# Transformer block with rotary causal attention and a top-two mixture of experts

A Trainium2 kernel in Tile, and a series of changes to it. Each change is traced through the code, then its result is given.

The kernel normalises 2048 tokens in four groups of 512, projects them for eight pairs of heads, and runs causal attention with split high and low operands on TensorE, adding each output projection into `xacc`. A second normalisation and a router in `second` pick two experts per token, and indirect DMAs scatter the token rows into the DRAM buffer `xs`, ordered by expert. The expert loop then loads 128-row tiles from `xs` and passes them through five staggered stages, with each tile's expert number held in a register. The first `NFULL` tiles are loaded before the last group is routed, because they are full without it; a shared expert and the weighted expert outputs are added at the end. Tracked dependencies between tiles and slot releases within each tag order the engines, and declared groups of disjoint DRAM rows drop order that is not needed.

## The inputs

The reference program's inputs, by name, type and shape:

~~~text
L0_attn_x: float32 [8, 256, 256]
L0_attn_wq: float32 [256, 16, 128]
L0_attn_wk: float32 [256, 16, 128]
L0_attn_wv: float32 [256, 16, 128]
L0_attn_wo: float32 [16, 128, 256]
L0_ffn_gate_w: float32 [8, 256]
L0_ffn_w1: float32 [8, 256, 176]
L0_ffn_w3: float32 [8, 256, 176]
L0_ffn_w2: float32 [8, 176, 256]
L0_ffn_sw1: float32 [256, 352]
L0_ffn_sw3: float32 [256, 352]
L0_ffn_sw2: float32 [352, 256]
~~~

## The kernel

This version passes the check below.

~~~python
import math
from contextlib import ExitStack, nullcontext
import concourse.bass as bass
import concourse.tile as tile
from concourse import mybir
from concourse.masks import make_identity
from concourse._compat import with_exitstack
F16 = mybir.dt.float16
F32 = mybir.dt.float32
FR = mybir.dt.float32r
BF = mybir.dt.bfloat16
I32 = mybir.dt.int32
U32 = mybir.dt.uint32
AF = mybir.ActivationFunctionType
ALU = mybir.AluOpType
PSUM = bass.MemoryType.PSUM
P = 128
D = 256
ROW = D + 2
B = 8
S = 256
NH = 16
NT = B * S
NBLK = NT // P
NPAIR = NH // 2
EPS = 1e-5
QS = 32.0
VS = 32.0
PS_ = 1024.0
OS = 32.0
WS = 1024.0
NEG = -1e30
class Attn:
    def __init__(self, ctx, tc, x, wpk, rope):
        nc = self.nc = tc.nc
        self.tc = tc
        self.x, self.wpk = x, wpk
        cp = self.cp = ctx.enter_context(tc.tile_pool(name="cp", bufs=1))
        self.sm = ctx.enter_context(tc.tile_pool(name="sm", bufs=2))
        self.wq = ctx.enter_context(tc.tile_pool(name="wq", bufs=2, side="right"))
        self.pj = tc.alloc_tile_pool(name="pj", bufs=2, side="right", reuse_waits="tile")
        self.wk = tc.alloc_tile_pool(name="at", bufs=2, reuse_waits="tile")
        self.dp = ctx.enter_context(tc.tile_pool(name="dr", bufs=1, space=bass.MemoryType.DRAM))
        self.ps = ctx.enter_context(tc.tile_pool(name="ps", bufs=2, space=PSUM))
        self.pp = tc.alloc_tile_pool(name="pp", bufs=PJB, space=PSUM, reuse_waits="tile")
        self.xacc = cp.tile([P, NBLK, D], F32, tag="xacc", name="xacc")
        self.ident = cp.tile([P, P], F32, tag="ident", name="ident")
        make_identity(nc, self.ident)
        self.rope = self.pj.tile([P, 3, S], F32, tag="rope", name="rope", bufs=1)
        self.mask = self.wk.tile([P, 2 * P], BF, tag="mask", name="mask", bufs=1)
        nc.gpsimd.memset(self.mask, 0.0)
        nc.gpsimd.affine_select(
            out=self.mask[:, P:], in_=self.mask[:, P:], pattern=[[-1, P]], compare_op=ALU.is_ge, fill=NEG, base=0,
            channel_multiplier=1,
        )
        xv = x.rearrange("(n p) d -> p n d", p=P)
        for p in range(4):
            nc.sync.dma_start(out=self.xacc[:, 4 * p : 4 * p + 4, :], in_=xv[:, 4 * p : 4 * p + 4, :])
            if p == 0:
                self.load_w(0)
        nc.scalar.dma_start(out=self.rope, in_=rope)
        self.pow_ = cp.tile([P, 4], F32, tag="pow", name="pow_")
        nc.gpsimd.memset(self.pow_, -0.5)
        self.xT = [None] * 4
        self.proj_done = False
    def norm(self, p, rows=None):
        nc, sm = self.nc, self.sm
        mv = sm.tile([P, 4, 2], F32, tag="mv", name=f"mv{p}")
        xb = self.xacc[:, 4 * p : 4 * p + 4, :]
        for j in range(4):
            st = sm.tile([P, 6], F32, tag="st", name=f"st{p}_{j}")
            nc.vector.bn_stats(out=st, in_=xb[:, j, :])
            nc.vector.bn_aggr(out=mv[:, j, :], in_=st)
            if j % 2:
                yield
        va = sm.tile([P, 4], F32, tag="va", name=f"va{p}")
        nc.vector.tensor_scalar(va, mv[:, :, 1], EPS, None, ALU.add)
        r = sm.tile([P, 4], F32, tag="rs", name=f"rs{p}")
        nc.gpsimd.tensor_tensor(r, va, self.pow_, ALU.pow)
        t = sm.tile([P, 4], F32, tag="rt", name=f"rt{p}")
        nc.vector.tensor_tensor(t, r, va, ALU.mult)
        nc.vector.scalar_tensor_tensor(t, t, -0.5, r, ALU.mult, ALU.mult)
        nc.vector.scalar_tensor_tensor(r, t, 1.5, r, ALU.add, ALU.mult)
        if rows is None:
            xn = sm.tile([P, 4, ROW], F32, tag="xn", name=f"xn{p}", bufs=4)
        else:
            xn = rows
        yield
        for j in range(4):
            nc.vector.tensor_scalar(
                xn[:, j, 0:D], xb[:, j, :], mv[:, j, 0:1], r[:, j : j + 1], ALU.subtract, ALU.mult
            )
            if j % 2:
                yield
        xh = self.cp.tile([P, 2, 512], FR, tag="xh", name=f"xh{p}", bufs=4)
        xl = self.cp.tile([P, 2, 512], FR, tag="xl", name=f"xl{p}", bufs=4)
        for c in range(2):
            pt = self.bank(None if rows is None else p, [P, 512], f"xt{p}_{c}")
            for j in range(4):
                nc.tensor.transpose(pt[:, j * P : (j + 1) * P], xn[:, j, c * P : (c + 1) * P], self.ident)
            nc.scalar.copy(out=xh[:, c, :], in_=pt)
            nc.vector.tensor_tensor(xl[:, c, :], pt, xh[:, c, :].bitcast(F32), ALU.subtract)
            yield
        self.xT[p] = (xh, xl)
    def bank(self, p, shape, name):
        if p is None:
            return self.pp.tile(shape, F32, tag="proj", name=name)
        if p == 3:
            return self.ps.tile(shape, F32, tag="s", name=name, bufs=SB)
        if BANK == "pw":
            return self.ps.tile(shape, F32, tag="pw", name=name, bufs=PWB)
        if self.proj_done:
            return self.pp.tile(shape, F32, tag="xt", name=name, bufs=1)
        return self.pp.tile(shape, F32, tag="proj", name=name)
    def load_w(self, hp):
        nc = self.nc
        self.wst = self.pj.tile([P, 2048], F32, tag="wst", name=f"wst{hp}", bufs=1)
        nc.sync.dma_start(out=self.wst, in_=self.wpk[hp])
    def split(self, hi, lo, src, eng=None):
        nc = self.nc
        nc.scalar.copy(out=hi, in_=src)
        (eng or nc.gpsimd).tensor_tensor(lo, src, hi.bitcast(F32), ALU.subtract)
    def split_w(self, hp):
        nc = self.nc
        w = self.wq.tile([P, 2, 1536], FR, tag="w", name=f"w{hp}")
        o = self.wk.tile([P, 2, 512], F16, tag="wo", name=f"wo{hp}", bufs=WOB)
        for c in range(3):
            sl = slice(512 * c, 512 * c + 512)
            self.split(w[:, 0, sl], w[:, 1, sl], self.wst[:, sl])
        nc.scalar.activation(o[:, 0, :], self.wst[:, 1536:], AF.Copy, scale=WS)
        nc.vector.scalar_tensor_tensor(o[:, 1, :], self.wst[:, 1536:], WS, o[:, 0, :], ALU.mult, ALU.subtract)
        self.w[hp], self.o[hp] = w, o
    def proj(self, hp, p, ch):
        nc, wk, ps = self.nc, self.wk, self.ps
        xh, xl = self.xT[p]
        if ch == 0:
            self.units[hp, p] = u = {"w": self.w[hp], "o": self.o[hp]}
            u["ri"] = self.pj.tile([P, 2, 2, 2, 512], F16, tag="ri", name=f"ri{hp}_{p}", bufs=1)
        u = self.units[hp, p]
        wh, wl = u["w"][:, 0, :], u["w"][:, 1, :]
        if ch < 4:
            t, m = divmod(ch, 2)
            ri = u["ri"]
            if m == 0:
                u["xy"] = self.pj.tile([P, 4, 512], F32, tag="xy", name=f"xy{hp}_{p}_{t}", bufs=2)
            xy = u["xy"]
            pp = self.pp.tile([P, 512], F32, tag="proj", name=f"pp{hp}_{p}_{t}{m}")
            o = t * 256 + m * 128
            i = 0
            for c in range(2):
                for a, b in ((wh, xh), (wh, xl), (wl, xh)):
                    nc.tensor.matmul(
                        pp, a[:, c * 768 + o : c * 768 + o + 128], b[:, c, :], start=i == 0, stop=i == 5
                    )
                    i += 1
            def rot(eng, dst, src, tab):
                k = dst.shape[1]
                eng.tensor_tensor(
                    dst.rearrange("p a (b s) -> p a b s", b=2),
                    src.rearrange("p (a b s) -> p a b s", a=1, b=2).broadcast_to([P, k, 2, S]),
                    tab.rearrange("p a (b s) -> p a b s", b=1).broadcast_to([P, k, 2, S]),
                    ALU.mult,
                )
            if m == 0:
                rot(nc.vector, xy[:, 0:4:3, :], pp, self.rope[:, 0:2, :])
            elif (OFF if hp < 6 or (2 * p + hp - 6) < OFFN else OFF2)[t] == 0:
                rot(nc.vector, xy[:, 1:3, :], pp, self.rope[:, 0:3:2, :])
            else:
                off = (OFF if hp < 6 or (2 * p + hp - 6) < OFFN else OFF2)[t]
                p2 = self.pj.tile([P, 512], F32, tag="p2", name=f"p2{hp}_{p}_{t}", bufs=1)
                nc.scalar.copy(out=p2, in_=pp)
                if off == 1:
                    rot(nc.vector, xy[:, 1:2, :], pp, self.rope[:, 0:1, :])
                    rot(nc.gpsimd, xy[:, 2:3, :], p2, self.rope[:, 2:3, :])
                else:
                    rot(nc.gpsimd, xy[:, 1:3, :], p2, self.rope[:, 0:3:2, :])
            if m == 1:
                r = self.pj.tile([P, 2, 512], F32, tag="r", name=f"r{hp}_{p}_{t}", bufs=2)
                nc.gpsimd.tensor_tensor(r, xy[:, 0:2, :], xy[:, 2:4, :], ALU.add)
                nc.scalar.copy(out=ri[:, :, t, 0, :], in_=r)
                nc.gpsimd.tensor_tensor(ri[:, :, t, 1, :], r, ri[:, :, t, 0, :], ALU.subtract)
            if ch == 3:
                u["qk"] = []
                for h in range(2):
                    d = wk.tile([P, 2, 2, 512], F16, tag="qk", name=f"qk{hp}_{p}_{h}", bufs=4)
                    for m in range(2):
                        nc.sync.dma_start(out=d[64 * m : 64 * m + 64], in_=ri[64 * h : 64 * h + 64, m])
                    u["qk"].append(d)
            return
        g = ch - 4
        if g == 0:
            u["vh"] = wk.tile([P, 4, D], F16, tag="vh", name=f"vh{hp}_{p}")
            u["vl"] = wk.tile([P, 4, D], F16, tag="vl", name=f"vl{hp}_{p}")
        vh, vl = u["vh"], u["vl"]
        pv = self.pp.tile([P, 2, D], F32, tag="proj", name=f"pv{hp}_{p}_{g}")
        for j in range(2):
            tb = 2 * g + j
            i = 0
            for c in range(2):
                for a, b in ((xh, wh), (xh, wl), (xl, wh)):
                    nc.tensor.matmul(
                        pv[:, j, :],
                        a[:, c, tb * P : tb * P + P],
                        b[:, c * 768 + 512 : c * 768 + 768],
                        start=i == 0,
                        stop=i == 5,
                    )
                    i += 1
        nc.scalar.activation(vh[:, 2 * g : 2 * g + 2, :], pv, AF.Copy, scale=VS)
        nc.vector.scalar_tensor_tensor(
            vl[:, 2 * g : 2 * g + 2, :], pv, VS, vh[:, 2 * g : 2 * g + 2, :], ALU.mult, ALU.subtract
        )
    QB = ((0, 128), (128, 384))
    def scores(self, u, n, k):
        nc, wk, ps = self.nc, self.wk, self.ps
        sc = -1.0 / math.sqrt(128.0) / (QS * QS)
        h, b = divmod(k, 2)
        d = u["qk"][h]
        s = ps.tile([P, 384], F32, tag="s", name=f"s{n}", bufs=SB)
        o = b * S
        for q, (lo, hi) in enumerate(self.QB):
            for i, (x, y) in enumerate(((0, 0), (0, 1), (1, 0))):
                nc.tensor.matmul(
                    s[:, lo:hi],
                    d[:, 0, x, o + q * P : o + q * P + P],
                    d[:, 1, y, o : o + hi - lo],
                    start=i == 0,
                    stop=i == 2,
                )
        l = wk.tile([P, 384], F32, tag="l", name=f"l{n}", bufs=LB)
        mx = wk.tile([P, 2], F32, tag="mx", name=f"mx{n}", bufs=4)
        sm = wk.tile([P, 2], F32, tag="sm", name=f"sm{n}", bufs=4)
        rs = wk.tile([P, 2], F32, tag="rc", name=f"rc{n}", bufs=4)
        for q, (lo, hi) in enumerate(self.QB):
            nc.vector.tensor_tensor_reduce(
                l[:, lo:hi], s[:, lo:hi], self.mask[:, 256 - (hi - lo) :], sc, 3e38, ALU.add, ALU.min,
                mx[:, q : q + 1],
            )
        for q, (lo, hi) in enumerate(self.QB):
            nc.scalar.activation(
                l[:, lo:hi], l[:, lo:hi], AF.Exp, bias=mx[:, q : q + 1], scale=-1.0,
                accum_out=sm[:, q : q + 1],
            )
        nc.vector.reciprocal(rs, sm)
        nc.vector.tensor_scalar(rs, rs, PS_, None, ALU.mult)
        t = wk.tile([P, 2, 384], F16, tag="t", name=f"t{n}", bufs=TB)
        for q, (lo, hi) in enumerate(self.QB):
            r = rs[:, q : q + 1]
            nc.scalar.activation(t[:, 0, lo:hi], l[:, lo:hi], AF.Copy, scale=r)
            nc.vector.scalar_tensor_tensor(t[:, 1, lo:hi], l[:, lo:hi], r, t[:, 0, lo:hi], ALU.mult, ALU.subtract)
        tt = wk.tile([P, 2, 384], F16, tag="tt", name=f"tt{n}", bufs=TTB)
        nc.sync.dma_start_transpose(
            out=tt.rearrange("p a (b q) -> p (a b) q", b=3), in_=t.rearrange("p a k -> p (a k)")
        )
        u["t", k] = tt[:, 0, :], tt[:, 1, :]
    def values(self, u, n, k):
        nc, wk, ps = self.nc, self.wk, self.ps
        h, b = divmod(k, 2)
        if b == 0:
            u["po"] = ps.tile([P, 2, S], F32, tag="po", name=f"po{n}", bufs=POB)
        if k == 0:
            u["oh"] = wk.tile([P, 2, 512], F16, tag="oh", name=f"oh{n}", bufs=OHB)
            u["ol"] = wk.tile([P, 2, 512], F16, tag="ol", name=f"ol{n}", bufs=OHB)
        po, (th, tl), vh, vl = u["po"], u["t", k], u["vh"], u["vl"]
        hs = slice(h * P, h * P + P)
        i = 0
        blk = ((0, 0, 256, 0), (1, 256, 384, 128))
        for x, y, bl in ((vh, th, blk), (vl, th, blk), (vh, tl, blk)):
            for kb, lo, hi, q in bl:
                nc.tensor.matmul(
                    po[:, b, q:256], x[:, 2 * b + kb, hs], y[:, lo:hi], start=i == 0, stop=i == 5,
                )
                i += 1
        if b == 1:
            pf = po.rearrange("p b s -> p (b s)")
            oh, ol = u["oh"][:, h, :], u["ol"][:, h, :]
            nc.scalar.activation(oh, pf, AF.Copy, scale=OS / (VS * PS_))
            nc.vector.scalar_tensor_tensor(ol, pf, OS / (VS * PS_), oh, ALU.mult, ALU.subtract)
    def outproj(self, us, n, p, g):
        nc, ps = self.nc, self.ps
        pw = ps.tile([P, 2, D], F32, tag="pw", name=f"pw{n}{g}", bufs=PWB)
        for j in range(2):
            tb = 2 * g + j
            ops = [
                (a[:, h, tb * P : tb * P + P], u["o"][:, w, h * 256 : h * 256 + 256])
                for u in us
                for a, w in ((u["oh"], 0), (u["oh"], 1), (u["ol"], 0))
                for h in range(2)
            ]
            for i, (a, b) in enumerate(ops):
                nc.tensor.matmul(pw[:, j, :], a, b, start=i == 0, stop=i == len(ops) - 1)
        xs = self.xacc[:, 4 * p + 2 * g : 4 * p + 2 * g + 2, :]
        nc.vector.scalar_tensor_tensor(xs, pw, 1.0 / (OS * WS), xs, ALU.mult, ALU.add)
    def run(self):
        self.units = {}
        self.w, self.o = {}, {}
        uk = [(hp, p) for hq in range(0, NPAIR, 2) for p in range(4) for hp in (hq, hq + 1)]
        chunks = [(i, c) for i in range(len(uk)) for c in range(6)]
        ci = 0
        def nextchunk():
            nonlocal ci
            if ci >= len(chunks):
                return
            i, c = chunks[ci]
            hp, p = uk[i]
            ci += 1
            if c == 0:
                if p == 0:
                    self.split_w(hp)
                    if hp + 1 < NPAIR:
                        self.load_w(hp + 1)
                if i + 1 == len(uk):
                    self.last_unit()
                if hp == 0:
                    list(self.norm(p))
            self.proj(hp, p, c)
            if ci == len(chunks):
                self.pj.release()
                self.pp.release()
                self.proj_done = True
                self.after_proj()
        for _ in range(LEAD):
            nextchunk()
        def stage(i, name, k):
            if not 0 <= i < len(uk):
                return
            hp, p = uk[i]
            u = self.units[hp, p]
            n = f"{hp}_{p}_{k}"
            if name == "A":
                self.scores(u, n, k)
            elif name == "C":
                self.values(u, n, k)
            else:
                j, i = i, i - 1 + i % 2
                if i > 0:
                    if j == i if i >= len(uk) - EARLY else j - i == k:
                        us = [self.units[uk[i - 1]], self.units[uk[i]]]
                        self.outproj(us, n, uk[i][1], k)
        slots = SLOTS
        todo, bg = [], 0
        for i in range(len(uk) + 1):
            for sl in slots:
                for d, name, k in sl:
                    if i + d < len(uk):
                        stage(i + d, name, k)
                nextchunk()
                bg += BG
                while bg >= 1:
                    bg -= 1
                    with self.tc.high_priority(offset=HP):
                        if todo and next(todo[0], self) is self:
                            todo.pop(0)
            for n in range(len(uk) - 8, len(uk) - 2):
                if n % 2 and i == n + (1 if n >= len(uk) - EARLY else 2):
                    todo.append(self.second(uk[n][1]))
        self.wk.release()
        with self.tc.high_priority(offset=HP):
            for g in todo:
                list(g)
    def last_unit(self):
        pass
    def after_proj(self):
        pass
    def second(self, p):
        yield
def _slots(text):
    return [[(-w.count("-"), w[0], int(w[1])) for w in sl.split()] for sl in text.split("|")]
SLOTS = _slots("C1- A0|C2- A1|C3- A2|A3|W0- C0|W1-")
LEAD = 10
BG = .5
EARLY = 2
HP, HP3 = 500, 1000
WOB, OHB = 4, 3
SAB = 1
FPOOL = 1, 4
BANK = "proj"
TAIL = 3
W2V = 16
W13V = 0
YA, AA = 2, 0
XB = 16
LB, TB, TTB = 3, 2, 4
POB, PWB, PJB, SB = 1, 1, 4, 2
OFF = 1, 0
OFF2, OFFN = (2, 0), 4
E = 8
FF = 176
FH = 88
STR = NT + P
PADROW = E * STR
NTILE = 39
NFULL = 16
NCST = 2 * E + E * E + NBLK + NTILE
BIG = 1 << 20
def tc_after(tc, l, i):
    return tc.issue_after(l[i]) if i < len(l) else nullcontext()
class Block(Attn):
    def __init__(self, ctx, tc, x, wpk, rope, cst, gT, w13, w2, sw13, sw2, out):
        super().__init__(ctx, tc, x, wpk, rope)
        nc, cp = self.nc, self.cp
        self.gT, self.w13, self.w2, self.sw13, self.sw2, self.out = gT, w13, w2, sw13, sw2, out
        dp = self.dp
        self.xs = dp.tile([PADROW + P, ROW], F32, tag="xs", name="xs")
        self.y = dp.tile([NT, 2, D], F32, tag="y", name="y")
        self.cst = cp.tile([P, NCST], F32, tag="cst", name="cst")
        nc.scalar.dma_start(out=self.cst, in_=cst)
        self.ones = cp.tile([P, P], F16, tag="ones", name="ones")
        nc.gpsimd.memset(self.ones, 1.0)
        self.tri = cp.tile([P, P], F16, tag="tri", name="tri")
        nc.gpsimd.affine_select(
            out=self.tri, in_=self.ones, pattern=[[1, P]], compare_op=ALU.is_gt, fill=0.0, base=0, channel_multiplier=-1
        )
        c = 2 * E + E * E
        self.c_e, self.c_row, self.c_tri = self.cst[:, 0:E], self.cst[:, E : 2 * E], self.cst[:, 2 * E : c]
        self.c_tok, self.c_tile = self.cst[:, c : c + NBLK], self.cst[:, c + NBLK :]
        pad = self.pj.tile([P, ROW], F32, tag="r", name="pad", padded_shape=[P, 1024])
        nc.gpsimd.memset(pad, 0.0)
        nc.gpsimd.memset(pad[:, D : D + 1], float(BIG))
        self.pad = dp.tile([P, ROW], F32, tag="padd", name="padd")
        nc.scalar.dma_start(out=self.pad, in_=pad)
        nc.scalar.dma_start(out=self.xs[PADROW : PADROW + P], in_=pad)
        self.carry = cp.tile([P, 1, E], F16, tag="carry", name="carry")
        nc.vector.tensor_scalar(self.carry[:, 0, :], self.c_row, 1.0 / P, None, ALU.mult)
        gst = cp.tile([P, 2, E], F32, tag="gst", name="gst")
        nc.scalar.dma_start(out=gst, in_=gT)
        self.g = cp.tile([P, 2, 2, E], FR, tag="g", name="g")
        self.split(self.g[:, :, 0, :], self.g[:, :, 1, :], gst)
        self.rows = [None] * 4
        self.gw = [None] * 4
        self.pe_ins, self.sp_ins, self.regs = [], [], [None, None]
        self.si_ins = []
        self.tabs = []
    def last_unit(self):
        nc = self.nc
        s13 = self.wq.tile([P, 2, 2, 4 * FF], FR, tag="w", name="s13", padded_shape=[P, 2, 2, 768])
        self.s13h, self.s13l = s13[:, 0], s13[:, 1]
        st = self.pj.tile([P, 2, 4 * FF], F32, tag="wst", name="st13", bufs=1, padded_shape=[P, 2, 1024])
        nc.sync.dma_start(out=st, in_=self.sw13)
        self.split(self.s13h, self.s13l, st)
    def after_proj(self):
        tc = self.tc
        self.mw = tc.alloc_tile_pool(name="mw", bufs=2, side="right", reuse_waits="tile")
        self.pp = tc.alloc_tile_pool(name="mp", bufs=2, space=PSUM, reuse_waits="tile")
    def wide_weights(self):
        nc, mw = self.nc, self.mw
        s2 = self.wq.tile([P, 2, 3, 512], FR, tag="w", name="s2")
        self.s2h, self.s2l = s2[:, 0, :, 0:D], s2[:, 1, :, 0:D]
        ah, al = [[s2[:, x, c, D:] for c in range(3)] for x in range(2)]
        a0 = mw.tile([P, 2, 256], FR, tag="sa0", name="sa0", bufs=1)
        self.sa = (ah, al), ([a0[:, 0]] + ah[1:], [a0[:, 1]] + al[1:])
        for c, n in ((0, P), (1, P), (2, 96)):
            st = mw.tile([n, D], F32, tag="st", name=f"st2{c}", bufs=3, padded_shape=[P, 2 * FF])
            nc.sync.dma_start(out=st, in_=self.sw2[c * P : c * P + n])
            self.split(self.s2h[:n, c, :], self.s2l[:n, c, :], st)
        self.w13h = mw.tile([P, 2, E, 2 * FF], FR, tag="w13h", name="w13h", bufs=1)
        self.w13l = mw.tile([P, 2, E, 2 * FF], FR, tag="w13l", name="w13l", bufs=1)
        for e in range(E):
            for c in range(2):
                st = mw.tile([P, 2 * FF], F32, tag="st", name=f"st{e}{c}", bufs=3)
                nc.sync.dma_start(out=st, in_=self.w13[e, :, c, :])
                self.split(self.w13h[:, c, e, :], self.w13l[:, c, e, :], st, nc.vector if (2 * e + c) % 16 < W13V else None)
    def second(self, p):
        rows = self.rows[p] = self.sm.tile([P, 4, ROW], F32, tag="xn", name=f"rows{p}", bufs=4)
        self.nc.gpsimd.tensor_copy(rows[:, :, D], self.c_tok[:, 4 * p : 4 * p + 4])
        yield from self.norm(p, rows)
        yield from self.route(p)
    def scatter(self, p, si):
        nc, tc = self.nc, self.tc
        for k in range(2):
            for j in range(4):
                ins = nc.gpsimd.indirect_dma_start(
                    out=self.xs,
                    out_offset=bass.IndirectOffsetOnAxis(ap=si[:, 4 * k + j : 4 * k + j + 1], axis=0),
                    in_=self.rows[p][:, j, :],
                    in_offset=None,
                )
                self.disjoint(ins.ins, p)
                if j % 2:
                    yield
    def disjoint(self, ins, p):
        self.tc.declare_no_dep(ins, group="rows", reason="disjoint rows")
        if p == 3:
            self.tc.declare_no_dep(ins, group="full", reason="full tiles of the earlier groups")
        self.tc.add_to_no_dep_group("rows", ins)
    def fills(self, pc):
        nc, tc, sm = self.nc, self.tc, self.sm
        i0 = sm.tile([1, E], I32, tag="i0", name="i0", bufs=1)
        nc.vector.tensor_copy(i0, pc[0:1, :])
        for e in range(E):
            if e % 4 == 0:
                rows = nc.values_load_multi_w_load_instructions(
                    i0[0:1, e : e + 4], engines=[nc.sync.engine], min_val=0, max_val=(E - 1) * STR + NT,
                    skip_runtime_bounds_check_because="an expert has at most NT rows",
                )[1]
            ins = nc.sync.dma_start(out=self.xs[bass.ds(rows[e % 4], P), :], in_=self.pad)
            self.disjoint(ins.ins, 3)
    def route(self, p):
        nc, sm, ps = self.nc, self.sm, self.ps
        xh, xl = self.xT[p]
        pg = self.bank(p, [P, 4, 2, E], f"pg{p}")
        for j in range(4):
            i = 0
            for c in range(2):
                for a in (xh, xl):
                    nc.tensor.matmul(
                        pg[:, j], a[:, c, j * P : (j + 1) * P], self.g[:, c], start=i == 0, stop=i == 3
                    )
                    i += 1
        lg = sm.tile([P, 4, E], F32, tag="lg", name=f"lg{p}")
        nc.vector.tensor_reduce(lg, pg.rearrange("p j h e -> p j e h"), mybir.AxisListType.X, ALU.add)
        yield
        mx = sm.tile([P, 4, E], F32, tag="gmx", name=f"gmx{p}")
        ix = sm.tile([P, 4, E], U32, tag="gix", name=f"gix{p}")
        for j in range(4):
            nc.vector.max(out=mx[:, j, :], in_=lg[:, j, :])
            nc.vector.max_index(out=ix[:, j, :], in_max=mx[:, j, :], in_values=lg[:, j, :])
        oh = sm.tile([P, 2, 4, E], F16, tag="goh", name=f"goh{p}")
        nc.vector.tensor_tensor(
            oh,
            ix[:, :, 0:2].rearrange("p j (k o) -> p k j o", o=1).broadcast_to([P, 2, 4, E]),
            self.c_e.rearrange("p (k j e) -> p k j e", k=1, j=1).broadcast_to([P, 2, 4, E]),
            ALU.is_equal,
        )
        yield
        pr = self.bank(p, [P, 1, 4, E], f"pr{p}")
        nc.tensor.matmul(pr[:, 0], self.ones, self.carry.broadcast_to([P, 4, E]), start=True, stop=False)
        for k in range(2):
            nc.tensor.matmul(pr[:, 0], self.tri, oh[:, k], start=False, stop=False)
            for j in range(1, 4):
                nc.tensor.matmul(
                    pr[:, 0, j:, :], self.ones, oh[:, k, 0 : 4 - j, :], start=False, stop=k == 1 and j == 3
                )
        th = sm.tile([P, 4, 1], F32, tag="gth", name=f"gth{p}")
        nc.vector.tensor_tensor(th, mx[:, :, 0:1], mx[:, :, 1:2], ALU.subtract)
        nc.scalar.activation(th, th, AF.Tanh, scale=0.5)
        yield
        so = sm.tile([P, 2, 4, E], F32, tag="gso", name=f"gso{p}")
        nc.vector.tensor_tensor(so, oh, pr.broadcast_to([P, 2, 4, E]), ALU.mult)
        si = sm.tile([P, 8], U32, tag="gsi", name=f"gsi{p}", bufs=4)
        sf = sm.tile([P, 8], F32, tag="gsf", name=f"gsf{p}")
        nc.vector.tensor_reduce(sf, so.rearrange("p k j e -> p (k j) e"), mybir.AxisListType.X, ALU.add)
        nc.vector.tensor_copy(si, sf)
        nc.vector.tensor_copy(self.rows[p][:, :, D + 1 : ROW], ix[:, :, 0:1])
        gw = self.gw[p] = self.cp.tile([P, 2, 4], F32, tag=f"gw{p}", name=f"gw{p}")
        for k in range(2):
            nc.vector.tensor_scalar(gw[:, k, :], th[:, :, 0], 0.5 - k, 0.5, ALU.mult, ALU.add)
        cs = sm.tile([P, 4, E], F16, tag="gcs", name=f"gcs{p}")
        nc.vector.tensor_tensor(cs, oh[:, 0], oh[:, 1], ALU.add)
        nc.vector.tensor_tensor(cs[:, 0:2], cs[:, 0:2], cs[:, 2:4], ALU.add)
        nc.vector.tensor_tensor(self.carry, self.carry, cs[:, 0:1], ALU.add)
        nc.vector.tensor_tensor(self.carry, self.carry, cs[:, 1:2], ALU.add)
        yield
        yield from self.scatter(p, si)
    def counts(self, name):
        pc = self.ps.tile([P, E], F32, tag="s", name=name, bufs=SB)
        self.nc.tensor.matmul(pc, self.ones, self.carry[:, 0, :], start=True, stop=True)
        return pc
    def spread(self, name, n, nt, w, tiles):
        nc, mx = self.nc, self.mx
        cu = mx.tile([P, E, E], F32, tag="cu", name="cu" + name, bufs=1)
        nc.vector.tensor_tensor(
            cu, nt.broadcast_to([P, E, E]), self.c_tri.rearrange("p (a b) -> p a b", a=E), ALU.mult
        )
        ce = mx.tile([P, 1, E], F32, tag="ce", name="ce" + name, bufs=1)
        nc.vector.tensor_reduce(ce[:, 0, :], cu, mybir.AxisListType.X, ALU.add)
        ge = mx.tile([P, 2, n, E], F32, tag="ge", name="ge" + name, bufs=1)
        nc.vector.tensor_tensor(
            ge[:, 0], ce.broadcast_to([P, n, E]),
            tiles.rearrange("p (j o) -> p j o", o=1).broadcast_to([P, n, E]), ALU.is_le,
        )
        nc.vector.tensor_tensor(ge[:, 1], ge[:, 0], w.broadcast_to([P, n, E]), ALU.mult)
        te = mx.tile([P, 2, n], F32, tag="te" + name, name="te" + name, bufs=1)
        nc.vector.tensor_reduce(te, ge, mybir.AxisListType.X, ALU.add)
        return ce, te
    def table(self, name, n, te, first):
        nc, mx, cp = self.nc, self.mx, self.cp
        t = mx.tile([1, 3, n], F32, tag="tr", name="tr" + name, bufs=1)
        nc.vector.tensor_tensor(t[:, 2, :], first, te[0:1, 1, :], ALU.subtract)
        nc.vector.tensor_scalar(t[:, 2, :], t[:, 2, :], float(P), None, ALU.mult)
        nc.vector.scalar_tensor_tensor(t[:, 0, :], te[0:1, 0, :], float(STR), t[:, 2, :], ALU.mult, ALU.add)
        nc.vector.tensor_scalar(t[:, 0, :], t[:, 0, :], float(PADROW), None, ALU.min)
        nc.vector.tensor_scalar(t[:, 1, :], te[0:1, 0, :], float(E - 1), None, ALU.min)
        tab = cp.tile([1, 2, n], I32, tag="tab" + name, name="tab" + name)
        nc.vector.tensor_copy(tab, t[:, 0:2, :])
        self.tabs.append((tab, te[:, 0, :], n))
    def tables_full(self):
        nc, mx = self.nc, self.mx
        pc = self.counts("pca")
        i1 = mx.tile([P, E], I32, tag="i1", name="i1a", bufs=1)
        nf = mx.tile([P, 1, E], F32, tag="nf", name="nf", bufs=1)
        nc.vector.tensor_tensor(i1, pc, self.c_row, ALU.subtract)
        nc.vector.tensor_single_scalar(i1, i1, 7, op=ALU.logical_shift_right)
        nc.vector.tensor_copy(nf[:, 0, :], i1)
        tiles = self.c_tile[:, 0:NFULL]
        ce, te = self.spread("a", NFULL, nf, nf, tiles)
        self.table("a", NFULL, te, tiles[0:1])
        a = self.na = mx.tile([P, E + 1], F32, tag="na", name="na", bufs=1)
        nc.vector.memset(a[:, E:], 0.0)
        nc.vector.tensor_tensor(a[:, 0:E], nf[:, 0, :], ce[:, 0, :], ALU.subtract)
        nc.vector.tensor_scalar(a[:, 0:E], a[:, 0:E], float(NFULL), 0.0, ALU.add, ALU.max)
        nc.vector.tensor_tensor(a[:, 0:E], a[:, 0:E], nf[:, 0, :], ALU.min)
    def tables_rest(self):
        nc, mx = self.nc, self.mx
        pc = self.counts("pcb")
        self.fills(pc)
        i1 = mx.tile([P, E], I32, tag="i1", name="i1b", bufs=1)
        nt = mx.tile([P, 2, 1, E], F32, tag="nt", name="nt", bufs=1)
        nc.vector.scalar_tensor_tensor(i1, pc, 127.0, self.c_row, ALU.add, ALU.subtract)
        nc.vector.tensor_single_scalar(i1, i1, 7, op=ALU.logical_shift_right)
        nc.vector.tensor_copy(nt[:, 1, 0, :], i1)
        a, n = self.na, NTILE - NFULL
        nc.vector.tensor_tensor(nt[:, 0, 0, :], nt[:, 1, 0, :], a[:, 0:E], ALU.subtract)
        nc.vector.tensor_tensor(nt[:, 1, 0, :], nt[:, 1, 0, :], a[:, 1:], ALU.subtract)
        _, te = self.spread("b", n, nt[:, 0], nt[:, 1], self.c_tile[:, 0:n])
        first = mx.tile([1, n], F32, tag="fi", name="fi", bufs=1)
        nc.vector.tensor_scalar(first, self.c_tile[0:1, 0:n], a[0:1, 0:1], None, ALU.add)
        self.table("b", n, te, first)
    def entry(self, eng, kind, i, seq, back):
        b = i >= NFULL
        tab, _, n = self.tabs[b]
        j = i - NFULL * b
        if j % 4 == 0:
            with self.behind(seq, i - back):
                self.regs[kind] = self.nc.values_load_multi_w_load_instructions(
                    tab[:, kind, j : min(j + 4, n)],
                    engines=[eng],
                    min_val=0,
                    max_val=(PADROW, E - 1)[kind],
                    skip_runtime_bounds_check_because="the table is clamped to these bounds",
                )[1]
        return self.regs[kind][j % 4]
    def behind(self, seq, i):
        return self.tc.issue_after(seq[i]) if i >= 0 else nullcontext()
    def expert_weights(self):
        nc, mx = self.nc, self.mx
        self.w2h = mx.tile([FH, 2, E, D], FR, tag="w2h", name="w2h", bufs=1)
        self.w2l = mx.tile([FH, 2, E, D], FR, tag="w2l", name="w2l", bufs=1)
        for e in range(E):
            for c in range(2):
                st = self.mw.tile([FH, D], F32, tag="st", name=f"stb{e}{c}", bufs=3, padded_shape=[P, 2 * FF])
                nc.sync.dma_start(out=st, in_=self.w2[e, :, c, :])
                self.split(self.w2h[:, c, e, :], self.w2l[:, c, e, :], st, nc.vector if (2 * e + c) % 16 < W2V else None)
    def expert(self, i, stage):
        nc, mx, ps = self.nc, self.mx, self.ps
        if stage == 0:
            self.tile[i] = u = {}
            x = u["x"] = mx.tile([P, ROW], F32, tag="x", name=f"x{i}", bufs=XB)
            row = self.entry(nc.sync.engine, 0, i, self.sp_ins, 3)
            ins = nc.sync.dma_start(out=x, in_=self.xs[bass.ds(row, P), :]).ins
            self.sp_ins.append(ins)
            if i < NFULL:
                self.tc.add_to_no_dep_group("full", ins)
            b = i >= NFULL
            te = self.tabs[b][1][:, i - NFULL * b : i - NFULL * b + 1]
            u["id"] = mx.tile([P, 1], U32, tag="id", name=f"id{i}", bufs=24)
            nc.vector.scalar_tensor_tensor(
                u["id"], x[:, D + 1 : D + 2], te, x[:, D : D + 1], ALU.not_equal, ALU.add
            )
            return
        u = self.tile[i]
        x = u["x"]
        if stage == 1:
            xt = self.xb[:, i % 2]
            for c in range(2):
                nc.tensor.transpose(xt[:, c, :], x[:, c * P : (c + 1) * P], self.ident)
            xh = u["xh"] = mx.tile([P, 2, P], FR, tag="xh", name=f"exh{i}", bufs=2)
            xl = u["xl"] = mx.tile([P, 2, P], FR, tag="xl", name=f"exl{i}", bufs=2)
            nc.scalar.copy(out=xh, in_=xt)
            nc.vector.tensor_tensor(xl, xt, xh.bitcast(F32), ALU.subtract)
        elif stage == 2:
            xh, xl = u["xh"], u["xl"]
            u["e"] = self.entry(nc.tensor.engine, 1, i, self.pe_ins, 3)
            if i % 3 < 2:
                hg = ps.tile([P, 2 * FF], F32, tag="s", name=f"hg{i}", bufs=SB)
            else:
                hg = self.pp.tile([P, 2 * FF], F32, tag="hg", name=f"hg{i}", bufs=1)
            k = 0
            for a, b in ((xh, self.w13h), (xh, self.w13l), (xl, self.w13h)):
                for c in range(2):
                    w = b[:, c].rearrange("p e f -> p (e f)")
                    ins = nc.tensor.matmul(hg, a[:, c, :], w[:, bass.ds(u["e"] * (2 * FF), 2 * FF)], start=k == 0, stop=k == 5)
                    k += 1
            self.pe_ins.append(ins.ins)
            si = u["si"] = mx.tile([P, FF], F32, tag="si", name=f"si{i}", bufs=3)
            self.si_ins.append(nc.scalar.activation(si, hg[:, 0:FF], AF.Silu).ins)
            nc.vector.tensor_tensor(si, si, hg[:, FF:], ALU.mult)
        elif stage == 3:
            at = ps.tile([FH, 2, P], F32, tag="po", name=f"eat{i}", bufs=1)
            for c in range(2):
                nc.tensor.transpose(at[:, c, :], u["si"][:, c * FH : (c + 1) * FH], self.ident)
            ah = u["ah"] = mx.tile([FH, 2, P], FR, tag="ah", name=f"eah{i}", bufs=2)
            al = u["al"] = mx.tile([FH, 2, P], FR, tag="al", name=f"eal{i}", bufs=2)
            with tc_after(self.tc, self.si_ins, i + AA):
                nc.scalar.copy(out=ah, in_=at)
            nc.vector.tensor_tensor(al, at, ah.bitcast(F32), ALU.subtract)
        else:
            ah, al = u["ah"], u["al"]
            py = ps.tile([P, D], F32, tag="pw", name=f"py{i}", bufs=1)
            k = 0
            for a, b in ((ah, self.w2h), (ah, self.w2l), (al, self.w2h)):
                for c in range(2):
                    w = b[:, c].rearrange("p e f -> p (e f)")
                    nc.tensor.matmul(py, a[:, c, :], w[:, bass.ds(u["e"] * D, D)], start=k == 0, stop=k == 5)
                    k += 1
            yo = mx.tile([P, D], F32, tag="yo", name=f"yo{i}", bufs=2)
            with tc_after(self.tc, self.si_ins, i + YA):
                nc.scalar.copy(out=yo, in_=py)
            ins = nc.gpsimd.indirect_dma_start(
                out=self.y.rearrange("t k d -> (t k) d"),
                out_offset=bass.IndirectOffsetOnAxis(ap=u["id"], axis=0),
                in_=yo,
                in_offset=None,
                bounds_check=2 * NT - 1,
                oob_is_err=False,
            )
            self.tc.declare_no_dep(ins.ins, group="y", reason="disjoint rows")
            self.tc.add_to_no_dep_group("y", ins.ins)
    def shared(self, u, m):
        nc, mw, ps = self.nc, self.mw, self.ps
        p, g = divmod(u, 2)
        xh, xl = self.xT[p]
        ah, al = self.sa[u % 2]
        if m < 3:
            o, n = ((0, P), (P, P), (2 * P, 96))[m]
            q = self.pp.tile([P, 2, 256], F32, tag="sh", name=f"sp{p}{g}_{m}")
            for t in range(2):
                i = 0
                for c in range(2):
                    for a, b in ((self.s13h, xh), (self.s13h, xl), (self.s13l, xh)):
                        nc.tensor.matmul(
                            q[:n, t, :],
                            a[:, c, t * 2 * FF + o : t * 2 * FF + o + n],
                            b[:, c, 256 * g : 256 * g + 256],
                            start=i == 0,
                            stop=i == 5,
                        )
                        i += 1
            a = mw.tile([P, 256], F32, tag="sa", name=f"sa{p}{g}_{m}", bufs=SAB)
            nc.scalar.activation(a[:n], q[:n, 0, :], AF.Silu)
            nc.vector.tensor_tensor(a[:n], a[:n], q[:n, 1, :], ALU.mult)
            nc.scalar.copy(out=ah[m][:n], in_=a[:n])
            nc.vector.tensor_tensor(al[m][:n], a[:n], ah[m][:n].bitcast(F32), ALU.subtract)
            return
        po = self.pp.tile([P, 2, D], F32, tag="sh", name=f"sy{p}{g}")
        for j in range(2):
            i = 0
            for a, b in ((ah, self.s2h), (ah, self.s2l), (al, self.s2h)):
                for m, n in ((0, P), (1, P), (2, 96)):
                    nc.tensor.matmul(
                        po[:, j, :], a[m][:n, j * P : j * P + P], b[:n, m, :], start=i == 0, stop=i == 8
                    )
                    i += 1
        xs = self.xacc[:, 4 * p + 2 * g : 4 * p + 2 * g + 2, :]
        nc.vector.tensor_tensor(xs, po, xs, ALU.add)
    def finish(self):
        nc, mx = self.nc, self.mx
        ov = self.out.rearrange("(n p) d -> p n d", p=P)
        yv = self.y.rearrange("(n p) k d -> p n (k d)", p=P)
        for p in range(4):
            o = self.xacc[:, 4 * p : 4 * p + 4, :]
            for h in range(2):
                yt = self.sm.tile([P, 2, 2 * D], F32, tag="xn", name=f"yt{p}_{h}", bufs=4, padded_shape=[P, 2, 2 * ROW])
                nc.sync.dma_start(out=yt, in_=yv[:, 4 * p + 2 * h : 4 * p + 2 * h + 2, :])
                x = o[:, 2 * h : 2 * h + 2, :]
                eng = nc.gpsimd if 2 * p + h in FPOOL else nc.vector
                for k in range(2):
                    y = yt[:, :, k * D : k * D + D]
                    for j in range(2):
                        nc.scalar.activation(y[:, j], y[:, j], AF.Copy, scale=self.gw[p][:, k, 2 * h + j : 2 * h + j + 1])
                    eng.tensor_tensor(x, x, y, ALU.add)
            nc.scalar.dma_start(out=ov[:, 4 * p : 4 * p + 4, :], in_=o)
    def build(self):
        tc = self.tc
        self.run()
        self.mx = tc.alloc_tile_pool(name="mx", bufs=2, reuse_waits="tile")
        with tc.high_priority(offset=HP3):
            self.tables_full()
        self.wide_weights()
        self.expert_weights()
        self.tile = {}
        self.xb = self.pp.tile([P, 2, 2, P], F32, tag="xt", name="xb", bufs=1)
        for i in range(NFULL):
            self.expert(i, 0)
        with tc.high_priority(offset=HP3):
            list(self.second(3))
            self.tables_rest()
        for r in range(NTILE + 6):
            for st, lag in ((2, 4), (0, 0), (3, 5), (1, 2), (4, 6)):
                if (0 if st else NFULL) <= r - lag < NTILE:
                    self.expert(r - lag, st)
        for u in range(9):
            with tc.issue_after(self.pe_ins[-1]) if u >= 8 - TAIL else nullcontext():
                if u < 8:
                    self.shared(u, 0)
                if u:
                    self.shared(u - 1, 3)
                if u < 8:
                    self.shared(u, 1)
                    self.shared(u, 2)
        self.finish()
        self.mx.release()
        self.mw.release()
        self.pp.release()
@with_exitstack
def block_kernel(ctx: ExitStack, tc: tile.TileContext, *aps):
    Block(ctx, tc, *aps).build()
def layouts(x, wq, wk, wv, wo, gate_w, w1, w3, w2, sw1, sw3, sw2):
    import numpy as np
    x = np.ascontiguousarray(x.reshape(NT, D))
    def qk(w):
        return w.reshape(D, NPAIR, 2, 64, 2).transpose(1, 0, 4, 2, 3).reshape(NPAIR, D, 256)
    wvp = wv.reshape(D, NPAIR, 256).transpose(1, 0, 2)
    pk = np.concatenate([qk(wq), qk(wk), wvp], axis=2)
    pk = pk.reshape(NPAIR, 2, P, 768).transpose(0, 2, 1, 3).reshape(NPAIR, P, 1536)
    wop = wo.reshape(NPAIR, 2, P, D).transpose(0, 2, 1, 3).reshape(NPAIR, P, 512)
    wpk = np.ascontiguousarray(np.concatenate([pk, wop], axis=2))
    half = np.arange(64, dtype=np.float32)
    ts = np.power(np.float32(10000.0), np.float32(2.0) * half / np.float32(128)).astype(np.float32)
    ang = (np.arange(S, dtype=np.float32)[None, :] / ts[:, None]).astype(np.float32)
    c, s = np.cos(ang) * np.float32(QS), np.sin(ang) * np.float32(QS)
    rope = np.stack([c, s, -s], axis=1)
    rope = np.ascontiguousarray(np.concatenate([rope, rope], axis=0).astype(np.float32))
    tok = 2 * np.arange(NT).reshape(NBLK, P).T
    row = [np.arange(E), np.arange(E) * STR, np.tril(np.ones((E, E))).ravel(), None, np.arange(NTILE)]
    cst = np.concatenate([tok if v is None else np.tile(v, (P, 1)) for v in row], axis=1).astype(np.float32)
    def halves(w):
        return np.swapaxes(w.reshape(*w.shape[:-2], 2, -1, w.shape[-1]), -3, -2)
    gT = np.ascontiguousarray(halves(gate_w.T))
    w13 = np.ascontiguousarray(halves(np.concatenate([w1, w3], axis=2)))
    w2p = np.ascontiguousarray(halves(w2))
    sw13 = np.ascontiguousarray(halves(np.concatenate([sw1, sw3], axis=1)))
    return dict(
        x=x, wpk=wpk, rope=rope, cst=cst, gT=gT, w13=w13, w2=w2p, sw13=sw13, sw2=np.ascontiguousarray(sw2)
    )
_INS = [
    "L0_attn_x", "L0_attn_wq", "L0_attn_wk", "L0_attn_wv", "L0_attn_wo", "L0_ffn_gate_w",
    "L0_ffn_w1", "L0_ffn_w3", "L0_ffn_w2", "L0_ffn_sw1", "L0_ffn_sw3", "L0_ffn_sw2",
]
def kernel(**inputs):
    import numpy as np
    import concourse.bacc as bacc
    from concourse.bass_utils import run_bass_kernel_spmd
    arrays = layouts(*[np.asarray(inputs[n]) for n in _INS])
    nc = bacc.Bacc("TRN2", target_bir_lowering=False, num_devices=1)
    args = [
        nc.dram_tensor(n, a.shape, mybir.dt.from_np(a.dtype), kind="ExternalInput").ap() for n, a in arrays.items()
    ]
    args.append(nc.dram_tensor("out", (NT, D), F32, kind="ExternalOutput").ap())
    with tile.TileContext(nc, schedule_with_timeline_sim=True) as tc:
        block_kernel(tc, *args)
    r = run_bass_kernel_spmd(nc, [arrays], core_ids=[0])
    return r.results[0]["out"].reshape(B, S, D)
~~~

## The check

Each version is built for the chip and then run in the instruction-level simulator with its race detector on. The run must end, and the outputs must be finite and agree with the reference within bounds. A version can fail by a data race (a PSUM bank conflict among them), a semaphore race, a deadlock, NaN or inf, wrong values, a read of memory that it has not written, or a refusal by the build. The simulator fills memory that was never written with NaN and refuses most reads of bytes that still belong to an earlier tile. Tile gives a tile its slot at its first write; tiles of one tag take their slots in the order in which the code first writes them, while other ready work may be reordered; a deadlock over slots is found when the kernel is built.

## Change 1, to the kernel above

~~~diff
--- before.py
+++ after.py
@@ -163,13 +163,12 @@
                 )
             if m == 0:
                 rot(nc.vector, xy[:, 0:4:3, :], pp, self.rope[:, 0:2, :])
-            elif (OFF if hp < 6 or (2 * p + hp - 6) < OFFN else OFF2)[t] == 0:
+            elif OFF[t] == 0:
                 rot(nc.vector, xy[:, 1:3, :], pp, self.rope[:, 0:3:2, :])
             else:
-                off = (OFF if hp < 6 or (2 * p + hp - 6) < OFFN else OFF2)[t]
                 p2 = self.pj.tile([P, 512], F32, tag="p2", name=f"p2{hp}_{p}_{t}", bufs=1)
                 nc.scalar.copy(out=p2, in_=pp)
-                if off == 1:
+                if OFF[t] == 1:
                     rot(nc.vector, xy[:, 1:2, :], pp, self.rope[:, 0:1, :])
                     rot(nc.gpsimd, xy[:, 2:3, :], p2, self.rope[:, 2:3, :])
                 else:
@@ -379,18 +378,17 @@
 W2V = 16
 W13V = 0
 YA, AA = 2, 0
-XB = 16
+XB = 17
 LB, TB, TTB = 3, 2, 4
 POB, PWB, PJB, SB = 1, 1, 4, 2
 OFF = 1, 0
-OFF2, OFFN = (2, 0), 4
 E = 8
 FF = 176
 FH = 88
 STR = NT + P
 PADROW = E * STR
 NTILE = 39
-NFULL = 16
+NFULL = 17
 NCST = 2 * E + E * E + NBLK + NTILE
 BIG = 1 << 20
 def tc_after(tc, l, i):
@@ -651,12 +649,6 @@
             self.sp_ins.append(ins)
             if i < NFULL:
                 self.tc.add_to_no_dep_group("full", ins)
-            b = i >= NFULL
-            te = self.tabs[b][1][:, i - NFULL * b : i - NFULL * b + 1]
-            u["id"] = mx.tile([P, 1], U32, tag="id", name=f"id{i}", bufs=24)
-            nc.vector.scalar_tensor_tensor(
-                u["id"], x[:, D + 1 : D + 2], te, x[:, D : D + 1], ALU.not_equal, ALU.add
-            )
             return
         u = self.tile[i]
         x = u["x"]
@@ -668,6 +660,12 @@
             xl = u["xl"] = mx.tile([P, 2, P], FR, tag="xl", name=f"exl{i}", bufs=2)
             nc.scalar.copy(out=xh, in_=xt)
             nc.vector.tensor_tensor(xl, xt, xh.bitcast(F32), ALU.subtract)
+            b = i >= NFULL
+            te = self.tabs[b][1][:, i - NFULL * b : i - NFULL * b + 1]
+            u["id"] = mx.tile([P, 1], U32, tag="id", name=f"id{i}", bufs=8)
+            nc.vector.scalar_tensor_tensor(
+                u["id"], x[:, D + 1 : D + 2], te, x[:, D : D + 1], ALU.not_equal, ALU.add
+            )
         elif stage == 2:
             xh, xl = u["xh"], u["xl"]
             u["e"] = self.entry(nc.tensor.engine, 1, i, self.pe_ins, 3)
~~~

This change raises `NFULL` and `XB` to 17, computes `id` in stage 1 with eight buffers instead of stage 0 with 24, and uses `OFF` for every projection. Two things are to be checked: whether the first 17 tiles in `xs` are always filled without group 3's rows, and whether `mx` with 17 `x` buffers fits in SBUF beside the other open pools.

Groups 0 to 2 scatter 2 × 1536 = 3072 rows, or 24 × 128, ahead of the first 17 loads. The eight experts' remainders sum to at most 8 × 127 = 1016, and to a multiple of 128, so to at most 896. That leaves at least (3072 − 896) / 128 = 17 full tiles without any row of group 3. The first place holds.

Each buffer is padded to 32 bytes per partition, so one `x` takes 1056 bytes and 17 take 17952. `w2h` and `w2l` take 32768, `xh`, `xl`, `ah` and `al` 8192, `si` 2112, `yo` 2048, `id` 256, and the table tiles, `ge` at 1408 among them, 2624. `mx` asks for 65952 bytes.

Still open are `cp` with 51456, `sm` with 18784, `wq` with 24576 and `mw` with 52352, together 147168. The Trainium skill's page "SBUF — State Buffer" leaves about 208 KiB, 212992 bytes, after the DMA scratch. No more than 65824 remain, so `mx` does not fit.

Verdict: the build refuses it.

Result: the version was refused by the build.

~~~text
ValueError: Not enough space for pool "mx" with 64.40625 kb per partition, max_allocated=0 in MemoryType.SB. There was 64.125 kb per partition left
  Pool allocated at kernel.py:774
  line 849, in kernel: block_kernel(tc, *args)
~~~

## Change 2, to the kernel above

~~~diff
--- before.py
+++ after.py
@@ -163,13 +163,12 @@
                 )
             if m == 0:
                 rot(nc.vector, xy[:, 0:4:3, :], pp, self.rope[:, 0:2, :])
-            elif (OFF if hp < 6 or (2 * p + hp - 6) < OFFN else OFF2)[t] == 0:
+            elif OFF[t] == 0:
                 rot(nc.vector, xy[:, 1:3, :], pp, self.rope[:, 0:3:2, :])
             else:
-                off = (OFF if hp < 6 or (2 * p + hp - 6) < OFFN else OFF2)[t]
                 p2 = self.pj.tile([P, 512], F32, tag="p2", name=f"p2{hp}_{p}_{t}", bufs=1)
                 nc.scalar.copy(out=p2, in_=pp)
-                if off == 1:
+                if OFF[t] == 1:
                     rot(nc.vector, xy[:, 1:2, :], pp, self.rope[:, 0:1, :])
                     rot(nc.gpsimd, xy[:, 2:3, :], p2, self.rope[:, 2:3, :])
                 else:
@@ -379,18 +378,17 @@
 W2V = 16
 W13V = 0
 YA, AA = 2, 0
-XB = 16
+XB = 17
 LB, TB, TTB = 3, 2, 4
 POB, PWB, PJB, SB = 1, 1, 4, 2
 OFF = 1, 0
-OFF2, OFFN = (2, 0), 4
 E = 8
 FF = 176
 FH = 88
 STR = NT + P
 PADROW = E * STR
 NTILE = 39
-NFULL = 16
+NFULL = 17
 NCST = 2 * E + E * E + NBLK + NTILE
 BIG = 1 << 20
 def tc_after(tc, l, i):
@@ -564,7 +562,7 @@
         )
         ce = mx.tile([P, 1, E], F32, tag="ce", name="ce" + name, bufs=1)
         nc.vector.tensor_reduce(ce[:, 0, :], cu, mybir.AxisListType.X, ALU.add)
-        ge = mx.tile([P, 2, n, E], F32, tag="ge", name="ge" + name, bufs=1)
+        ge = self.mw.tile([P, 2, n, E], F32, tag="ge", name="ge" + name, bufs=1)
         nc.vector.tensor_tensor(
             ge[:, 0], ce.broadcast_to([P, n, E]),
             tiles.rearrange("p (j o) -> p j o", o=1).broadcast_to([P, n, E]), ALU.is_le,
@@ -651,12 +649,6 @@
             self.sp_ins.append(ins)
             if i < NFULL:
                 self.tc.add_to_no_dep_group("full", ins)
-            b = i >= NFULL
-            te = self.tabs[b][1][:, i - NFULL * b : i - NFULL * b + 1]
-            u["id"] = mx.tile([P, 1], U32, tag="id", name=f"id{i}", bufs=24)
-            nc.vector.scalar_tensor_tensor(
-                u["id"], x[:, D + 1 : D + 2], te, x[:, D : D + 1], ALU.not_equal, ALU.add
-            )
             return
         u = self.tile[i]
         x = u["x"]
@@ -668,6 +660,12 @@
             xl = u["xl"] = mx.tile([P, 2, P], FR, tag="xl", name=f"exl{i}", bufs=2)
             nc.scalar.copy(out=xh, in_=xt)
             nc.vector.tensor_tensor(xl, xt, xh.bitcast(F32), ALU.subtract)
+            b = i >= NFULL
+            te = self.tabs[b][1][:, i - NFULL * b : i - NFULL * b + 1]
+            u["id"] = mx.tile([P, 1], U32, tag="id", name=f"id{i}", bufs=8)
+            nc.vector.scalar_tensor_tensor(
+                u["id"], x[:, D + 1 : D + 2], te, x[:, D : D + 1], ALU.not_equal, ALU.add
+            )
         elif stage == 2:
             xh, xl = u["xh"], u["xl"]
             u["e"] = self.entry(nc.tensor.engine, 1, i, self.pe_ins, 3)
~~~

This change sets `NFULL` and `XB` to 17, moves `id` to stage 1 with eight buffers, drops `OFF2`, and allocates `ge` from `mw` instead of `mx`. Two things are to be checked: whether `mw` with `ge` and `mx` with 17 `x` buffers fit in SBUF together, and whether the 17 tiles loaded under group `full` never need rows scattered by group 3.

`ge` at n = 22 takes 2 × 22 × 8 × 4 = 1408 bytes per partition. With it `mw` holds 45056 for `w13h` and `w13l`, 4224 for `st`, 2048 for `sa0`, 1024 for `sa` and 1408 for `ge`: 53760. `mx` holds 17 `x` buffers of 1056 padded bytes, 17952 in all, 32768 for `w2h` and `w2l`, 8192 for `xh`, `xl`, `ah` and `al`, 2112 for `si`, 2048 for `yo`, 256 for `id` and 1216 for the other table tiles: 64544.

`cp` (51456), `sm` (18784) and `wq` (24576) are open as well. Of 224 KiB less 16 KiB of DMA scratch, 212992 bytes, these and `mw` leave no more than 64416. Moving `ge` between two pools that are open together frees nothing, and `mx` has no room.

Three groups scatter 3072 = 24 × 128 rows. The remainders sum to a multiple of 128 not above 1016, hence at most 896, so at least 17 tiles are full. The second place holds.

Verdict: the build refuses it.

Result: the version was refused by the build.

~~~text
ValueError: Not enough space for pool "mx" with 63.03125 kb per partition, max_allocated=0 in MemoryType.SB. There was 62.75 kb per partition left
  Pool allocated at kernel.py:774
  line 849, in kernel: block_kernel(tc, *args)
~~~

## Change 3, to the kernel above

~~~diff
--- before.py
+++ after.py
@@ -163,13 +163,12 @@
                 )
             if m == 0:
                 rot(nc.vector, xy[:, 0:4:3, :], pp, self.rope[:, 0:2, :])
-            elif (OFF if hp < 6 or (2 * p + hp - 6) < OFFN else OFF2)[t] == 0:
+            elif OFF[t] == 0:
                 rot(nc.vector, xy[:, 1:3, :], pp, self.rope[:, 0:3:2, :])
             else:
-                off = (OFF if hp < 6 or (2 * p + hp - 6) < OFFN else OFF2)[t]
                 p2 = self.pj.tile([P, 512], F32, tag="p2", name=f"p2{hp}_{p}_{t}", bufs=1)
                 nc.scalar.copy(out=p2, in_=pp)
-                if off == 1:
+                if OFF[t] == 1:
                     rot(nc.vector, xy[:, 1:2, :], pp, self.rope[:, 0:1, :])
                     rot(nc.gpsimd, xy[:, 2:3, :], p2, self.rope[:, 2:3, :])
                 else:
@@ -383,14 +382,13 @@
 LB, TB, TTB = 3, 2, 4
 POB, PWB, PJB, SB = 1, 1, 4, 2
 OFF = 1, 0
-OFF2, OFFN = (2, 0), 4
 E = 8
 FF = 176
 FH = 88
 STR = NT + P
 PADROW = E * STR
 NTILE = 39
-NFULL = 16
+NFULL = 17
 NCST = 2 * E + E * E + NBLK + NTILE
 BIG = 1 << 20
 def tc_after(tc, l, i):
@@ -651,12 +649,6 @@
             self.sp_ins.append(ins)
             if i < NFULL:
                 self.tc.add_to_no_dep_group("full", ins)
-            b = i >= NFULL
-            te = self.tabs[b][1][:, i - NFULL * b : i - NFULL * b + 1]
-            u["id"] = mx.tile([P, 1], U32, tag="id", name=f"id{i}", bufs=24)
-            nc.vector.scalar_tensor_tensor(
-                u["id"], x[:, D + 1 : D + 2], te, x[:, D : D + 1], ALU.not_equal, ALU.add
-            )
             return
         u = self.tile[i]
         x = u["x"]
@@ -668,6 +660,12 @@
             xl = u["xl"] = mx.tile([P, 2, P], FR, tag="xl", name=f"exl{i}", bufs=2)
             nc.scalar.copy(out=xh, in_=xt)
             nc.vector.tensor_tensor(xl, xt, xh.bitcast(F32), ALU.subtract)
+            b = i >= NFULL
+            te = self.tabs[b][1][:, i - NFULL * b : i - NFULL * b + 1]
+            u["id"] = mx.tile([P, 1], U32, tag="id", name=f"id{i}", bufs=8)
+            nc.vector.scalar_tensor_tensor(
+                u["id"], x[:, D + 1 : D + 2], te, x[:, D : D + 1], ALU.not_equal, ALU.add
+            )
         elif stage == 2:
             xh, xl = u["xh"], u["xl"]
             u["e"] = self.entry(nc.tensor.engine, 1, i, self.pe_ins, 3)
~~~

This change raises `NFULL` to 17 with `XB` left at 16, moves `id` to stage 1 with eight buffers, and uses `OFF` for every projection. Two things are to be checked: whether the seventeenth `x` load can get tile 0's slot without waiting on work queued behind it, and whether the first 17 tiles are always full before group 3's rows are scattered.

`for i in range(NFULL)` writes 17 `x` loads into 16 slots, so the load of tile 16 needs the slot of tile 0. That slot's release depends on every accessor of tile 0: its load, two transposes and `id`, the last three written later, in round 2. They need `ident`, the table from `tables_full`, an `id` slot, and `xb`, whose bank groups 0 to 2 give back. None needs tile 16 or a transfer behind it on `nc.sync`; the fills and later loads serve later tiles. From i = 17 on, the load stands in round i, after stage 1 of tile i − 16 in round i − 14.

Three groups scatter 3072 = 24 × 128 rows. Eight remainders sum to a multiple of 128 not above 1016, hence at most 896, which leaves at least 17 full tiles. Group 3's rows and the fills start at or beyond each expert's earlier count, so group `full` hides no shared row.

`id` lives from round i + 2 to i + 6 and its slot is wanted again in round i + 10, so eight buffers suffice.

Verdict: it passes the check.

Result: the version passed the check.

## Change 4, to the kernel above

~~~diff
--- before.py
+++ after.py
@@ -671,10 +671,7 @@
         elif stage == 2:
             xh, xl = u["xh"], u["xl"]
             u["e"] = self.entry(nc.tensor.engine, 1, i, self.pe_ins, 3)
-            if i % 3 < 2:
-                hg = ps.tile([P, 2 * FF], F32, tag="s", name=f"hg{i}", bufs=SB)
-            else:
-                hg = self.pp.tile([P, 2 * FF], F32, tag="hg", name=f"hg{i}", bufs=1)
+            hg = ps.tile([P, 2 * FF], F32, tag="s", name=f"hg{i}", bufs=SB)
             k = 0
             for a, b in ((xh, self.w13h), (xh, self.w13l), (xl, self.w13h)):
                 for c in range(2):
@@ -682,8 +679,8 @@
                     ins = nc.tensor.matmul(hg, a[:, c, :], w[:, bass.ds(u["e"] * (2 * FF), 2 * FF)], start=k == 0, stop=k == 5)
                     k += 1
             self.pe_ins.append(ins.ins)
-            si = u["si"] = mx.tile([P, FF], F32, tag="si", name=f"si{i}", bufs=3)
-            self.si_ins.append(nc.scalar.activation(si, hg[:, 0:FF], AF.Silu).ins)
+            si = u["si"] = mx.tile([P, FF], F32, tag="si", name=f"si{i}", bufs=2)
+            nc.scalar.activation(si, hg[:, 0:FF], AF.Silu)
             nc.vector.tensor_tensor(si, si, hg[:, FF:], ALU.mult)
         elif stage == 3:
             at = ps.tile([FH, 2, P], F32, tag="po", name=f"eat{i}", bufs=1)
~~~

This change takes every `hg` from tag `s`, cuts `si` to two buffers, and no longer appends the Silu instructions to `si_ins`. Two things are to be checked: whether the `SB` slots of `s` and two slots of `si` can rotate through stages 2 and 3 without a cycle, and whether the `ah` and `yo` copies are ordered correctly with `si_ins` empty.

`s` has two slots. `hg` of tile i is read by the Silu and the multiplication of the same stage 2, both written before tile i + 2 asks for its slot. `si` is written in round i + 4 and last read by the stage 3 transposes in round i + 5, while tile i + 2 first writes its `si` in round i + 6. Those transposes need the one `po` slot, freed by the `ah` and `al` lines of the tile before. `ah` and `al` are read by stage 4 in round i + 6 and their slots return in round i + 7. The `s` tiles of group 3 and of `counts` are consumed by lines before the loop. Every wait points at earlier code, so no circle exists.

With `si_ins` empty, `i < len(l)` is false and `tc_after` returns `nullcontext()`. The dropped edge set only issue order on ScalarE. Tracked dependencies still put the `ah` copy behind both transposes into `at`, the `yo` copy behind the six matmuls into `py`, and the scatter behind `yo`.

Verdict: it passes the check.

Result: the version passed the check.

## Change 5, on top of change 3

~~~diff
--- before.py
+++ after.py
@@ -378,10 +378,11 @@
 W2V = 16
 W13V = 0
 YA, AA = 2, 0
-XB = 16
+XB = 17
 LB, TB, TTB = 3, 2, 4
 POB, PWB, PJB, SB = 1, 1, 4, 2
 OFF = 1, 0
+OFF2, OFFN = (1, 1), 0
 E = 8
 FF = 176
 FH = 88
~~~

This change raises `XB` from 16 to 17 and defines the constants `OFF2` and `OFFN` again. Two things are to be checked: whether `mx` with 17 `x` buffers fits in SBUF beside `cp`, `sm`, `wq` and `mw`, and whether each `x` slot is released by its tile's transposes and `id` computation before the load 17 tiles later writes it.

`x` is 258 × 4 = 1032 bytes per partition, padded to 1056, and 17 buffers take 17952. `mx` adds 32768 for `w2h` and `w2l`, 8192 for `xh`, `xl`, `ah` and `al` with two buffers each, 2112 for `si`, 2048 for `yo`, 256 for `id`, and 2624 for the table tiles at `NFULL = 17`. The sum is 65952.

`cp` holds 51456, of which `xacc`, `xh` and `xl` make 49152. `sm` holds 18784, `wq` 2 × 12288 = 24576, and `mw` 52352. Together they take 147168 of the 212992 bytes, about 208 KiB, that the Trainium skill's page "SBUF — State Buffer" leaves usable per partition. No more than 65824 remain, so the pool cannot be placed. `OFF2` and `OFFN` have no reader and take no space.

The slots themselves would rotate. Tiles 0 to 16 get one each. Tile i's transposes and `id` stand in round i + 2, and the load of tile i + 17 in round i + 17. The space for the seventeenth buffer is what is missing.

Verdict: the build refuses it.

Result: the version was refused by the build.

~~~text
ValueError: Not enough space for pool "mx" with 64.40625 kb per partition, max_allocated=0 in MemoryType.SB. There was 64.125 kb per partition left
  Pool allocated at kernel.py:775
  line 850, in kernel: block_kernel(tc, *args)
~~~

## Change 6, on top of change 3

~~~diff
--- before.py
+++ after.py
@@ -368,7 +368,7 @@
 SLOTS = _slots("C1- A0|C2- A1|C3- A2|A3|W0- C0|W1-")
 LEAD = 10
 BG = .5
-EARLY = 2
+EARLY = 8
 HP, HP3 = 500, 1000
 WOB, OHB = 4, 3
 SAB = 1
@@ -382,13 +382,14 @@
 LB, TB, TTB = 3, 2, 4
 POB, PWB, PJB, SB = 1, 1, 4, 2
 OFF = 1, 0
+OFF2, OFFN = (1, 1), 0
 E = 8
 FF = 176
 FH = 88
 STR = NT + P
 PADROW = E * STR
 NTILE = 39
-NFULL = 17
+NFULL = 16
 NCST = 2 * E + E * E + NBLK + NTILE
 BIG = 1 << 20
 def tc_after(tc, l, i):
@@ -649,6 +650,12 @@
             self.sp_ins.append(ins)
             if i < NFULL:
                 self.tc.add_to_no_dep_group("full", ins)
+            b = i >= NFULL
+            te = self.tabs[b][1][:, i - NFULL * b : i - NFULL * b + 1]
+            u["id"] = mx.tile([P, 1], U32, tag="id", name=f"id{i}", bufs=24)
+            nc.vector.scalar_tensor_tensor(
+                u["id"], x[:, D + 1 : D + 2], te, x[:, D : D + 1], ALU.not_equal, ALU.add
+            )
             return
         u = self.tile[i]
         x = u["x"]
@@ -660,12 +667,6 @@
             xl = u["xl"] = mx.tile([P, 2, P], FR, tag="xl", name=f"exl{i}", bufs=2)
             nc.scalar.copy(out=xh, in_=xt)
             nc.vector.tensor_tensor(xl, xt, xh.bitcast(F32), ALU.subtract)
-            b = i >= NFULL
-            te = self.tabs[b][1][:, i - NFULL * b : i - NFULL * b + 1]
-            u["id"] = mx.tile([P, 1], U32, tag="id", name=f"id{i}", bufs=8)
-            nc.vector.scalar_tensor_tensor(
-                u["id"], x[:, D + 1 : D + 2], te, x[:, D : D + 1], ALU.not_equal, ALU.add
-            )
         elif stage == 2:
             xh, xl = u["xh"], u["xl"]
             u["e"] = self.entry(nc.tensor.engine, 1, i, self.pe_ins, 3)
~~~

This change sets `EARLY` to 8, returns `NFULL` to 16 and `id` to stage 0 with 24 buffers, and defines `OFF2` and `OFFN` without a use. Two things are to be checked: whether both `outproj` halves of a group precede its `second` in the code, and whether `pr` in `route` comes from a pool that stays open across the following `yield`.

Of the 32 entries in `uk`, 24 to 31 belong to the last two head pairs, two per group. With `EARLY = 8`, an odd unit from 25 on runs both `outproj` halves where `j == i`. For n = 25 these are `W0-` and `W1-` of iteration 26, in slots 4 and 5 counted from 0, after the values in slots 0 to 2. `second(0)` is appended when that iteration's slots are done; 27 and 29 follow the same count. The first place holds.

From iteration 27, `second(0)` advances in slots 1, 3 and 5. Steps 1 to 9 fill iterations 27 to 29; step 10 requests `pr` in slot 1 of iteration 30 and step 11 reads it. By then 10 + 6 × 30 = 190 of 192 chunks are written, so slot 1 writes the last one, and `nextchunk()` stands before the step. It replaces `pp` and sets `proj_done`, so `pr` comes from the new pool, open until `build` ends. Earlier `pt` and `pg` tiles are requested and read within one step.

Verdict: it passes the check.

Result: the version passed the check.
